# Two transformer layers with attention and routed feed-forward experts

A Trainium2 kernel in Tile, and a series of changes to it. Each change is traced through the code, then its result is given.

Layer 0 walks a Python list `items` of query blocks over sixteen units; each step issues scores for one item, scales the softmax weights of the item before on Pool, and transposes those of the item two before. `attend` pieces wait in `longs` and `shorts`, each group's `leave` writes its columns of the unit's `zT`, and `finish` projects `zT` into the resident `x`. Every second finished unit starts a token pair whose feed-forward steps are placed in `events` by a plan of step offsets, using single-buffered tiles of pool `side`; steps that the loop does not reach pass into `sides` for layer 1. `tc.manual_schedule(engines=order)` holds PE, Vector, Scalar and Pool to the order in which the code writes their instructions, so a tile's slot must be free before its next first write in that order. Layer 1 prepares a second attention from `xn2T` and sends tokens to experts through DRAM rows.

## The inputs

The reference program's inputs, by name, type and shape:

~~~text
L0_attn_x: float32 [2, 1024, 128]
L0_attn_Wq: float32 [16, 64, 128]
L0_attn_bq: float32 [16, 64]
L0_attn_Wk: float32 [16, 64, 128]
L0_attn_bk: float32 [16, 64]
L0_attn_Wv: float32 [16, 64, 128]
L0_attn_bv: float32 [16, 64]
L0_attn_proj: float32 [1024, 128]
L0_ffn_W: float32 [128, 128]
L0_ffn_Wp: float32 [32, 128]
L0_ffn_bp: float32 [32]
L0_ffn_sim: float32 [32, 4]
L0_ffn_temp: float32 [1]
L0_ffn_Wd0: float32 [1, 128]
L0_ffn_Wu0: float32 [128, 1]
L0_ffn_Wd1: float32 [2, 128]
L0_ffn_Wu1: float32 [128, 2]
L0_ffn_Wd2: float32 [4, 128]
L0_ffn_Wu2: float32 [128, 4]
L0_ffn_Wd3: float32 [8, 128]
L0_ffn_Wu3: float32 [128, 8]
L1_attn_W_k: float32 [128, 128]
L1_attn_W_v: float32 [128, 128]
L1_attn_W_o: float32 [128, 128]
L1_ffn_Wr1: float32 [128, 32]
L1_ffn_br1: float32 [32]
L1_ffn_Wr2: float32 [32, 8]
L1_ffn_br2: float32 [8]
L1_ffn_Ws1: float32 [128, 512]
L1_ffn_bs1: float32 [512]
L1_ffn_Ws2: float32 [512, 128]
L1_ffn_bs2: float32 [128]
L1_ffn_We1: float32 [8, 128, 512]
L1_ffn_be1: float32 [8, 512]
L1_ffn_We2: float32 [8, 512, 128]
L1_ffn_be2: float32 [8, 128]
~~~

## The kernel

This version passes the check below. Parts that the changes do not touch are left out, as marked.

~~~python
import math
from contextlib import ExitStack, contextmanager
import concourse.bass as bass
import concourse.tile as tile
from concourse import mybir
from concourse.masks import make_identity
from concourse._compat import with_exitstack
FP = mybir.dt.float32
AF = mybir.ActivationFunctionType
ALU = mybir.AluOpType
AX = mybir.AxisListType
P = 128
EPS = 1e-5
NEG = -1e30
@with_exitstack
def two_layers(ctx: ExitStack, tc: tile.TileContext, a: dict, out: bass.AP):
    nc = tc.nc
    V, S, G, T = nc.vector, nc.scalar, nc.gpsimd, nc.tensor
    B, SEQ, D = a["L0_attn_x"].shape
    H, DH, _ = a["L0_attn_Wq"].shape
    NC = H * DH // P
    NB = SEQ // P
    NT = B * NB
    TOK = B * SEQ
    NG = TOK // 512
    ranks = [a[f"L0_ffn_Wd{i}"].shape[0] for i in range(4)]
    roff = [sum(ranks[:i]) for i in range(4)]
    NR = sum(ranks)
    NP = a["L0_ffn_Wp"].shape[0]
    H1, DK = 16, 8
    NE, _, I = a["L1_ffn_We1"].shape
    NF = I // P
    NH = a["L1_ffn_Wr1"].shape[1]
    const = ctx.enter_context(tc.tile_pool(name="const", bufs=1))
    xnp = ctx.enter_context(tc.tile_pool(name="xnp", bufs=2))
    work = ctx.enter_context(tc.tile_pool(name="work", bufs=3))
    small = ctx.enter_context(tc.tile_pool(name="small", bufs=4))
    banks = {}
    @contextmanager
    def dealt(waits="pool", **tags):
        assert sum(n * size for n, size in tags.values()) == 8
        with tc.tile_pool(name="ps", bufs=1, space=bass.MemoryType.PSUM, reuse_waits=waits) as pool:
            banks.update(pool=pool, tags=tags)
            yield
    def bank(tag):
        n, size = banks["tags"][tag]
        return banks["pool"].tile([P, size, 512], FP, tag=tag, name=f"{tag}p", bufs=n)
    def big():
        return bank("big")
    def tr():
        return bank("tr").rearrange("p o (j q) -> p (o j) q", q=P)
    def acc():
        return bank("acc").rearrange("p o (j q) -> p (o j) q", q=P)
    def mm(o, lhsT, rhs, start=True, stop=True):
        T.matmul(o, lhsT=lhsT, rhs=rhs, start=start, stop=stop)
    def bcast(ap, axis, shape):
        return ap.unsqueeze(axis).to_broadcast(list(shape))
    x = const.tile([P, NT, D], FP, name="x")
# ... lines 59 to 62 left out
    ident = const.tile([P, P], FP, name="ident")
    make_identity(nc, ident)
    NS = (2 * SEQ + NE * (P - 1)) // P
    dram = ctx.enter_context(tc.tile_pool(name="dram", bufs=1, space=bass.MemoryType.DRAM))
    rows = [dram.tile([SEQ, D], FP, name=f"rows{b}") for b in range(B)]
    given = [dram.tile([NS * P, D], FP, name=f"given{b}") for b in range(B)]
    def rsqrt_parts(y, v, least, op):
        c = small.tile(list(v.shape), FP, tag="rsq", name="rsq")
        def bound():
            V.tensor_scalar(c, v, least, None, op)
        def guess():
            S.activation(y, c, AF.Ln)
            S.activation(y, y, AF.Exp, scale=-0.5)
        def refine():
            V.tensor_tensor(c, c, y, ALU.mult)
            V.tensor_tensor(c, c, y, ALU.mult)
            V.tensor_scalar(c, c, -0.5, 1.5, ALU.mult, ALU.add)
            V.tensor_tensor(y, y, c, ALU.mult)
        return bound, guess, refine
    def rsqrt(*of):
        for part in rsqrt_parts(*of):
            part()
    def layernorm_T():
        xnT = xnp.tile([P, TOK], FP, tag="xnT", name="xnT")
        for g in range(NG):
            mv = small.tile([P, 4, 2], FP, tag="mv", name="mv")
            for j in range(4):
                st = small.tile([P, V.BN_STATS_DIM], FP, tag="st", name="st")
                V.bn_stats(st, x[:, 4 * g + j, :])
                V.bn_aggr(mv[:, j, :], st)
            rstd = small.tile([P, 4], FP, tag="rstd", name="rstd")
            rsqrt(rstd, mv[:, :, 1], EPS, ALU.add)
            t = tr()
            for j in range(4):
                xn = work.tile([P, D], FP, tag="xn", name="xn")
# ... lines 98 to 103 left out
        return xnT
    def transposed(dst, src):
        n, m = src.shape
        t = tr()
        T.transpose(t[:m, 0, :n], src, ident[:n, :n])
        V.tensor_copy(dst, t[:m, 0, :n])
    wkT = const.tile([P, D], FP, name="wkT")
    m2 = const.tile([P, D], FP, name="m2")
    iota = const.tile([P, 1, NE], FP, name="iota")
    for e in range(NE):
        G.memset(iota[:, :, e : e + 1], float(NE - e))
    wr1 = const.tile([P, NH], FP, name="wr1")
    br1 = const.tile([NH, 1], FP, name="br1")
    wr2 = const.tile([NH, NE], FP, name="wr2")
    br2 = const.tile([P, 1, NE], FP, name="br2")
    be1 = const.tile([P, (NE + 1) * NF], FP, name="be1")
    be2 = const.tile([NE + 1, D], FP, name="be2")
    NQ = H1 // 4
    side_of = const.tile([P, 4], FP, name="side_of")
    pre = ExitStack()
    pp0 = pre.enter_context(tc.tile_pool(name="pre", bufs=1, side="right"))
    own = [pp0.tile([P, NB, H1, 32], FP, name="own0")]
    lT, rT = [[pp0.tile([P, SEQ], FP, name=f"{k}T0{g}") for g in range(2)] for k in "lr"]
    lT, rT = [lT], [rT]
    flat = lambda side, part: side.rearrange("p n h k -> p (n h) k")[:, :, part]
    def fill(side, eng):
        eng.memset(flat(side, slice(DK + 2, 32)), 0.0)
        eng.memset(flat(side, slice(DK + 2, DK + 3)), 1.0)
    def prepare(b, c, one, on, scratch):
        n = b * NB + 4 * c
        L = own[b][:, 4 * c : 4 * c + 4]
        w = {}
        def rows():
            qp = one()
            for j in range(4):
                mm(qp[:, j, :], xn2T[:, bass.ts(n + j, P)], wkT)
            q3 = qp.rearrange("p j (h k) -> p (j h) k", k=DK)
            (S.copy if on is S else V.tensor_copy)(flat(L, slice(0, DK)), q3)
            w["sq"] = scratch()
            G.tensor_tensor(w["sq"], flat(L, slice(0, DK)), flat(L, slice(0, DK)), ALU.mult)
        def squares():
            nsq = small.tile([P, 4 * H1], FP, tag="nsq", name="nsq", bufs=1)
            V.tensor_reduce(nsq, w["sq"], AX.X, ALU.add, negate=True)
            V.tensor_copy(flat(L, slice(DK, DK + 2)), bcast(nsq, 2, [P, 4 * H1, 2]))
        def turn(g, one=one, on=on):
            t = one()
            for j in range(4):
# ... lines 151 to 161 left out
    side = mid.enter_context(tc.tile_pool(name="side", bufs=1))
    W = NR + 4 + NP
    wall = side.tile([P, D + W], FP, name="wall")
    brow = side.tile([P, 1, W], FP, name="brow")
    wu = side.tile([P, 2, D], FP, name="wu")
    G.memset(wu, 0.0)
    downs = [side.tile([P, P], FP, name=f"down{i}") for i in range(2)]
# ... lines 169 to 171 left out
    with ExitStack() as l0:
        wp = l0.enter_context(tc.tile_pool(name="l0w", bufs=1))
        wqkvT = wp.tile([P, 3, H * DH], FP, name="wqkvT")
        RH = SEQ // H
        M2 = H // 2
        assert 2 * DH == P and 2 * RH == P and NC == NB and NB == 8
        proj = wp.tile([P, M2, D], FP, name="proj")
        bz = wp.tile([P, H], FP, name="bz")
        bqk = wp.tile([P, 2 * NC], FP, name="bqk")
        mask = wp.tile([P, SEQ], FP, name="mask")
# ... lines 182 to 188 left out
        qkv = l0.enter_context(tc.tile_pool(name="qkv", bufs=3))
        zp = l0.enter_context(tc.tile_pool(name="zp", bufs=3))
        early = l0.enter_context(ExitStack())
        early.enter_context(dealt(big=(2, 2), tr=(2, 1), acc=(2, 1)))
        stage = early.enter_context(tc.tile_pool(name="stage", bufs=1))
        nat = []
        for i, k in enumerate("qkv"):
            w = stage.tile([P, NC, D], FP, name=f"nat_{k}")
# ... lines 197 to 201 left out
        bnat = stage.tile([2 * NC, P], FP, name="bnat")
# ... lines 203 to 207 left out
        vnat = stage.tile([H, 2, DH], FP, name="vnat")
# ... lines 209 to 216 left out
        for k, src in names.items():
            raw[k] = stage.tile(list(src.shape), FP, name=f"raw_{k}")
            nc.gpsimd.dma_start(raw[k], src)
        raw["wd"] = stage.tile([NR, D], FP, name="raw_wd")
        raw["wu"] = stage.tile([P, P], FP, name="raw_wu")
# ... lines 222 to 229 left out
        simI = stage.tile([NP, 4 + NP], FP, name="simI")
        nc.gpsimd.dma_start(simI[:, :4], a["L0_ffn_sim"])
        bp = stage.tile([NP, 1], FP, name="bp")
        nc.gpsimd.dma_start(bp, a["L0_ffn_bp"].unsqueeze(1))
        temp = stage.tile([P, 1], FP, name="temp")
# ... lines 235 to 239 left out
        raw["be1"] = stage.tile([(NE + 1) * NF, P], FP, name="raw_be1")
# ... lines 241 to 245 left out
        xn2T = xnp.tile([P, TOK], FP, tag="xnT", name="xn2T")
# ... lines 247 to 253 left out
        def sides_of_rows():
            row = stage.tile([P, 4, 4, 32], FP, name="row")
# ... lines 256 to 264 left out
        def small_weights():
# ... lines 266 to 276 left out
            sq = stage.tile([NP, 4], FP, name="simsq")
            V.tensor_tensor(sq, sim, sim, ALU.mult)
            ones = stage.tile([NP, P], FP, name="ones")
# ... lines 280 to 282 left out
            colscale = stage.tile([P, 4], FP, name="colscale")
# ... lines 284 to 297 left out
            wvT = stage.tile([P, D], FP, name="wvT")
            woT = stage.tile([P, D], FP, name="woT")
            transposed(wvT, raw["wv"])
            transposed(woT, raw["wo"])
            bd = stage.tile([P, D], FP, name="bd")
            t = tr()
            mm(t[:, 0, :], wvT, wkT)
            V.tensor_scalar(bd, t[:, 0, :], 1.0 / math.sqrt(DK), None, ALU.mult)
            bd3 = bd.rearrange("p (h k) -> p h k", k=DK)
            G.affine_select(
# ... lines 308 to 313 left out
            )
            t = tr()
            mm(t[:, 0, :], bd, woT)
            V.tensor_copy(m2, t[:, 0, :])
        SC = 1.0 / math.sqrt(DH)
        def project(unit):
            b, c = divmod(unit["n"], NC)
            q = unit["q"] = qkv.tile([P, NB, 2, DH], FP, tag="q", name="q")
            k = unit["k"] = qkv.tile([P, SEQ], FP, tag="k", name="k")
            v = unit["v"] = qkv.tile([P, NB, P], FP, tag="v", name="v", bufs=4)
            cols = bass.ts(c, P)
            def heads(which, xs):
                t = acc().rearrange("p j q -> p (j q)")
                for hh in range(2):
                    hs = slice(hh * DH, (hh + 1) * DH)
                    mm(t[hs, :], wqkvT[:, which, c * P + hh * DH : c * P + (hh + 1) * DH], xs)
                return t
            def do_q(j, xs):
                t = heads(0, xs)
                S.activation(
                    q[:, 4 * j : 4 * j + 4].rearrange("p i r u -> p i u r"),
                    t.rearrange("p (i u r) -> p i u r", r=2, u=DH),
                    AF.Identity, bias=bqk[:, c : c + 1], scale=-SC,
                )
            def do_k(j, xs):
                t = heads(1, xs)
                V.tensor_scalar(k[:, bass.ts(j, 512)], t, bqk[:, NC + c : NC + c + 1], None, ALU.add)
            def do_v(j, xs):
                t = acc()
                for i in range(4):
                    for half in range(2):
                        hs = slice(half * DH, (half + 1) * DH)
                        mm(t[hs, i, :], xs[:, i * P + half * DH : i * P + (half + 1) * DH], wqkvT[:, 2, cols])
                S.copy(v[:, 4 * j : 4 * j + 4, :], t)
            out = []
            for f in (do_q, do_k, do_v):
                for j in range(SEQ // 512):
                    xs = xnT[:, b * SEQ + j * 512 : b * SEQ + (j + 1) * 512]
                    out.append(lambda f=f, j=j, xs=xs: f(j, xs))
            return out
        def scores(it):
            i, unit = it["i"], it["unit"]
            n = (i + 1) * P
            it["sc"] = [bank("sc").rearrange("p c q -> p (c q)")[:, :n] for hh in range(2)]
            for o in range(0, n, 512):
                w = min(512, n - o)
                for hh in range(2):
                    hs = slice(hh * DH, (hh + 1) * DH)
                    mm(
                        it["sc"][hh][:, o : o + w],
                        unit["q"][hs, i].rearrange("p r u -> p (r u)"), unit["k"][hs, o : o + w],
                    )
        def weigh(it):
            n = (it["i"] + 1) * P
            it["sum"] = small.tile([P, 2], FP, tag="sums", name="sums")
            it["p"] = []
            for hh in range(2):
                nmax = small.tile([P, 1], FP, tag="nmax", name="nmax")
                p = pp.tile([P, SEQ], FP, tag=f"p{hh}", name=f"p{hh}")
# ... lines 373 to 381 left out
        def divide(it):
            n = (it["i"] + 1) * P
            r = small.tile([P, 2], FP, tag="rz", name="rz")
            V.reciprocal(r, it["sum"])
            for hh in range(2):
                p = it["p"][hh]
                G.tensor_scalar(p[:, :n], p[:, :n], r[:, hh : hh + 1], SC, ALU.mult, ALU.mult)
        def flip(it, *heads):
            i, g = it["i"], it["i"] // 2
            group = it["group"]
            for hh in heads:
                if i % 2 == 0:
                    group["pT", hh] = tp.tile(
                        [P, 2 * g + 2, 2, 2, DH], FP, tag=f"pT{g}{hh}", name=f"pT{g}{hh}"
                    )
            t = bank("flip").rearrange("p r (j u) -> p r j u", u=DH)
            for k, hh in enumerate(heads):
                it["t", hh] = t[:, :, 4 * k : 4 * k + i + 1, :]
                for j in range(i + 1):
                    for r in range(2):
                        rs = slice(r * DH, (r + 1) * DH)
                        T.transpose(it["t", hh][:, r, j, :], it["p"][hh][rs, bass.ts(j, P)], ident[rs, rs])
        def keep(it, hh):
            i = it["i"]
            copy = (V.tensor_copy, S.copy)[hh]
            copy(
                it["group"]["pT", hh][:, : i + 1, i % 2].rearrange("p j r u -> p r j u"), it["t", hh]
            )
        def attend(group):
            g, unit = group["g"], group["unit"]
            v = unit["v"]
            z = zs[:, 256 * (g // 2) : 256 * (g // 2) + 256]
            def head(hh):
                for j in range(2 * g + 2):
                    i0 = max(0, j - 2 * g)
                    for r in range(2):
                        mm(
                            z[r * DH : (r + 1) * DH, hh * P + i0 * DH : (hh + 1) * P],
                            v[:, j, hh * DH : (hh + 1) * DH],
                            group["pT", hh][:, j, i0:, r, :],
                            start=j == 0, stop=j == 2 * g + 1,
                        )
            def leave():
                zT, c = unit["zT"], unit["n"] % NC
                V.tensor_tensor(
                    zT[:, :, :, 16 * g : 16 * g + 16].rearrange("p m h q -> p h q m"),
                    z.rearrange("p (h q m) -> p h q m", h=2, m=M2),
                    bz[:, 2 * c : 2 * c + 2].unsqueeze(2).unsqueeze(3).to_broadcast([P, 2, 16, M2]), ALU.add,
                )
                if g == 3:
                    ends.append(unit)
            if g < 2:
                return [lambda: (head(0), head(1), leave())]
            return [lambda: head(0), lambda: (head(1), leave())]
        def finish(unit):
            o2 = acc()
            n, zT = unit["n"], unit["zT"]
            for m in range(M2):
                for hh in range(2):
                    mm(
                        o2[hh * DH : (hh + 1) * DH, 0, :], zT[:, m, hh, :], proj[:, m, :],
                        start=m == 0, stop=m == M2 - 1,
                    )
            V.tensor_tensor(x[:, n, :], o2[:, 0, :], x[:, n, :], ALU.add)
        def measure(pair, j):
            st = small.tile([P, V.BN_STATS_DIM], FP, tag="st", name="st")
            V.bn_stats(st, x[:, pair["n0"] + j, :])
            V.bn_aggr(pair["mv"][:, j, :], st)
        def normed(pair, both):
            n0 = pair["n0"]
            def first():
                pair["mv"] = small.tile([P, 2, 2], FP, tag="mv2", name="mv2")
                measure(pair, 0)
            def start():
                measure(pair, 1)
                pair["rstd"] = small.tile([P, 2], FP, tag="rstd2", name="rstd2")
                pair["parts"] = rsqrt_parts(pair["rstd"], pair["mv"][:, :, 1], EPS, ALU.add)
                pair["parts"][0]()
            def guess():
                pair["parts"][1]()
            def end():
                pair["parts"][2]()
                xn = pair["xn"] = side.tile([P, 2, D], FP, tag="xn2", name="xn2", bufs=2)
                for j in range(2):
                    G.tensor_scalar(
                        xn[:, j, :], x[:, n0 + j, :], pair["mv"][:, j, 0:1], pair["rstd"][:, j : j + 1],
                        ALU.subtract, ALU.mult,
                    )
            return ([first] if both else []) + [start, guess, end]
        def turned(xs, dst):
            t = spare[0]()
            for j in range(xs.shape[1]):
                for half in range(2):
                    hs = slice(half * DH, (half + 1) * DH)
                    mm(t[hs, j, :], xs[:, j, hs], ident)
            spare[1](dst, t[:, : xs.shape[1], :].rearrange("p j q -> p (j q)"))
        def tokens(lhsT, rhs, n, tag):
            t = spare[0]().rearrange("p j q -> p (j q)").rearrange("p (t q) -> p t q", t=2)
            for j in range(2):
                for half in range(2):
                    hs = slice(half * DH, (half + 1) * DH)
                    mm(t[hs, j, :n], lhsT(j)[:, hs], rhs(j))
            o = side.tile([P, 2, n], FP, tag=tag, name=tag)
            spare[1](o, t[:, :, :n])
            return o
        s2 = [P, 2, 4]
        def feed_forward(n0):
            pair = {"n0": n0}
            pair["mv"] = small.tile([P, 2, 2], FP, tag="mv2", name="mv2")
            x2 = x[:, n0 : n0 + 2, :]
            def turn():
                xT = pair["xT"] = side.tile([P, 2 * P], FP, tag="xT", name="xT")
                turned(pair["xn"], xT)
            def project():
                pair["o"] = tokens(lambda j: pair["xT"][:, bass.ts(j, P)], lambda j: wall, D + W, "o")
            def split():
                o = pair["o"]
                G.tensor_tensor(x2, x2, o[:, :, :D], ALU.add)
                r = pair["r"] = side.tile([P, 2, W], FP, tag="r", name="r")
                G.tensor_tensor(r, o[:, :, D:], brow.to_broadcast([P, 2, W]), ALU.add)
                p2 = pair["p2"] = side.tile([P, 2, NP], FP, tag="p2", name="p2")
                G.tensor_tensor(p2, r[:, :, NR + 4 :], r[:, :, NR + 4 :], ALU.mult)
            def rank():
                red = pair["red"] = small.tile([P, 2], FP, tag="red2", name="red2")
                V.tensor_reduce(red, pair["p2"], AX.X, ALU.add)
                pair["norm"] = small.tile([P, 2], FP, tag="norm2", name="norm2")
                pair["parts"] = rsqrt_parts(pair["norm"], red, 1e-24, ALU.max)
                pair["parts"][0]()
            def guess_norm():
                pair["parts"][1]()
            def scale():
                pair["parts"][2]()
                lg = pair["lg"] = small.tile(s2, FP, tag="lg2", name="lg2")
                V.tensor_tensor(lg, pair["r"][:, :, NR : NR + 4], bcast(pair["norm"], 2, s2), ALU.mult)
            def order():
                lg = pair["lg"]
                top = small.tile([P, 2], FP, tag="top2", name="top2")
                hot = pair["hot"] = small.tile(s2, FP, tag="hot2", name="hot2")
                V.tensor_reduce(top, lg, AX.X, ALU.max)
                V.tensor_tensor(hot, lg, bcast(top, 2, s2), ALU.is_equal)
                V.tensor_tensor(lg, lg, bcast(top, 2, s2), ALU.subtract)
            def soften():
                S.activation(pair["lg"], pair["lg"], AF.Exp)
            def choose():
                red, hot, lg, r = pair["red"], pair["hot"], pair["lg"], pair["r"]
                V.tensor_tensor(hot, hot, iota[:, :, :4].to_broadcast(s2), ALU.mult)
# ... lines 528 to 532 left out
                V.tensor_tensor(hot, hot, bcast(red, 2, s2), ALU.mult)
            def weight():
                hot, r = pair["hot"], pair["r"]
                d = pair["d"] = downs[(n0 // 2) % 2]
                for e in range(4):
                    part = slice(roff[e], roff[e] + ranks[e])
# ... lines 539 to 542 left out
            def turn_down():
                dT = pair["dT"] = side.tile([P, P], FP, tag="dT", name="dT")
                turned(pair["d"].unsqueeze(1), dT)
            def up():
                pair["u"] = tokens(lambda j: pair["dT"], lambda j: wu[:, j, :], D, "u")
            def add():
                G.tensor_tensor(x2, x2, pair["u"], ALU.add)
            def turn_again():
                turned(pair["xn"], xn2T[:, n0 * P : (n0 + 2) * P])
            start, guess, end = normed(pair, False)
            first2, start2, guess2, end2 = normed(pair, True)
            plan = [
                (4, start), (5, guess), (6, end), (14, turn), (17, project), (17, split), (18, rank),
                (19, guess_norm), (20, scale), (22, order), (23, soften), (24, choose), (24, weight),
                (25, turn_down), (29, up), (29, add), (30, first2), (32, start2), (33, guess2), (34, end2),
                (37, turn_again),
            ]
            if n0 >= NT - 6:
                plan = [
                    (4, start), (5, guess), (6, end), (7, turn), (8, project), (8, split), (10, rank),
                    (11, guess_norm), (12, scale), (12, order), (13, soften), (14, choose), (14, weight),
                    (15, turn_down), (16, up), (16, add), (18, first2), (18, start2), (19, guess2), (20, end2),
                    (21, turn_again),
                ]
            if n0 >= NT - 4:
                plan = [(at - 2, f) for at, f in plan]
            firsts = (guess, turn, project, guess_norm, soften, turn_down, up, guess2, turn_again)
            return pair, [(at, f in firsts, f) for at, f in plan]
        def scratch():
            q = qkv.tile([P, NB, 2, DH], FP, tag="q", name="sq").rearrange("p i r u -> p (i r u)")
            return q[:, : 4 * H1 * DK].rearrange("p (n k) -> p n k", k=DK)
        def ahead():
            (rows0, squares0, turn0), (rows1, squares1, turn1) = [
                prepare(0, c, acc, S, scratch) for c in range(2)
            ]
            turns.extend([turn0, turn1])
            return [rows0, lambda: (squares0(), rows1()), lambda: (squares1(), turn0(0)())] + [
                turn1(0), turn0(1), turn1(1)
            ]
        units = [{"n": n} for n in range(B * NC)]
        for unit in units:
            groups = [{"g": g, "unit": unit} for g in range(NB // 2)]
            unit["items"] = [{"unit": unit, "group": groups[i // 2], "i": i} for i in range(NB)]
        items = []
        for n in range(-1, len(units)):
            for i in range(4):
                if n >= 0:
                    items.append(units[n]["items"][4 + i])
                if n + 1 < len(units):
                    items.append(units[n + 1]["items"][i])
        transposed(bz, vnat.rearrange("h r d -> h (r d)"))
        V.tensor_scalar(bz, bz, SC, None, ALU.mult)
        V.tensor_scalar(bqk[:, :NC], bqk[:, :NC], -SC, None, ALU.mult)
        small_weights()
        sides_of_rows()
        early.close()
        pp = l0.enter_context(tc.tile_pool(name="pp", bufs=3))
        tp = l0.enter_context(tc.tile_pool(name="tp", bufs=1))
        l0.enter_context(dealt(sc=(2, 2), flip=(1, 2), z=(1, 1), acc=(1, 1)))
        for piece in project(units[0]):
            piece()
        zs = bank("z")[:, 0, :]
        longs, shorts, later, ends = [], [], [], []
        LAG = 2
        order = {
            mybir.EngineType.PE, mybir.EngineType.DVE, mybir.EngineType.Activation, mybir.EngineType.Pool
        }
        l0.enter_context(tc.manual_schedule(engines=order))
        fill(own[0], G)
        n = 0
        events = {}
        turns = []
        pair = None
        while n < len(items) + LAG or longs or shorts or ends or later:
            it = items[n] if n < len(items) else None
            old = items[n - LAG] if LAG <= n < len(items) + LAG else None
            now = events.pop(n, [])
            if it and it["i"] == 0:
                u = it["unit"]["n"]
                it["unit"]["zT"] = zp.tile([P, M2, 2, RH], FP, tag="zT", name="zT")
                later += project(units[u + 1]) if u + 1 < len(units) else ahead()
            both = old and old["i"] < 4
            if old:
                flip(old, *range(1 + both))
                keep(old, 0)
            if 1 <= n <= len(items):
                divide(items[n - 1])
            if it:
                scores(it)
            if old:
                if not both:
                    flip(old, 1)
                keep(old, 1)
            for first, f in now:
                if first:
                    f()
            if it:
                weigh(it)
            for first, f in now:
                if not first:
                    f()
            if shorts and (not it or it["i"] >= 4):
                shorts.pop(0)()
            if longs and (not it or it["i"] < 4 or it["unit"] is units[-1]):
                longs.pop(0)()
            if ends and (not it or it["i"] == 2 or it["unit"] is units[-1]):
                unit = ends.pop(0)
                finish(unit)
                if unit["n"] % 2 == 0:
                    pair, plan = feed_forward(unit["n"])
                    events.setdefault(n + 6, []).append((False, lambda pair=pair: measure(pair, 0)))
                else:
                    for at, first, f in plan:
                        events.setdefault(n + at, []).append((first, f))
            elif later and not (it and it["i"] == 5):
                later.pop(0)()
            if old and old["i"] % 2:
                (longs if old["i"] >= 4 else shorts).extend(attend(old["group"]))
            n += 1
    sides = [e for at in sorted(events) for e in sorted(events[at], key=lambda e: not e[0])]
    def first_max(hot, top, l, red, shape):
        V.tensor_reduce(top, l, AX.X, ALU.max)
        V.tensor_tensor(hot, l, bcast(top, 2, shape), ALU.is_equal)
        V.tensor_tensor(hot, hot, iota[:, :, : shape[2]].to_broadcast(shape), ALU.mult)
        V.tensor_reduce(red, hot, AX.X, ALU.max)
        V.tensor_tensor(hot, hot, bcast(red, 2, shape), ALU.is_equal)
    s8 = [P, NB, NE]
    xnT1 = []
    shared = {}
    def route(b, one, rp, cst):
        n0 = b * NB
        r = {}
        shared.setdefault("rp", rp)
        new = lambda k, shape, dt=FP: r.setdefault(k, rp.tile(shape, dt, name=f"{k}_{b}"))
        tokens = lambda c: slice((n0 + 4 * c) * P, (n0 + 4 * c + 4) * P)
        def stats(c):
            mv = r["mv"] if c else new("mv", [P, NB, 2])
            for j in range(4 * c, 4 * c + 4):
                st = small.tile([P, V.BN_STATS_DIM], FP, tag="st", name="st")
                V.bn_stats(st, x[:, n0 + j, :])
                V.bn_aggr(mv[:, j, :], st)
        def bound():
            new("rstd", [P, NB])
            r["parts"] = rsqrt_parts(r["rstd"], r["mv"][:, :, 1], EPS, ALU.add)
            r["parts"][0]()
        def guess():
            r["parts"][1]()
        def refine():
            r["parts"][2]()
            new("xn", [P, NB, D])
        def normal(c):
            for j in range(4 * c, 4 * c + 4):
                G.tensor_scalar(
                    r["xn"][:, j, :], x[:, n0 + j, :], r["mv"][:, j, 0:1], r["rstd"][:, j : j + 1],
                    ALU.subtract, ALU.mult,
                )
# ... lines 699 to 702 left out
        def turn(c):
            if not xnT1:
                xnT1.append(xnp.tile([P, TOK], FP, tag="xnT", name="xnT1"))
            t = one()
            for j in range(4):
                T.transpose(t[:, j, :], r["xn"][:, 4 * c + j, :], ident)
            V.tensor_copy(xnT1[0][:, tokens(c)], t.rearrange("p j q -> p (j q)"))
        def hidden(c):
            t = one().rearrange("p j q -> p (j q)")
            mm(t[:NH, :], wr1, xnT1[0][:, tokens(c)])
            hT = r["hT"] = rp.tile([NH, 512], FP, tag="rh", name="rh", bufs=1)
            V.tensor_scalar(hT, t[:NH, :], br1, 0.0, ALU.add, ALU.max)
        def logits(c):
            t = one()
            lg = r["lg"] if c else new("lg", s8)
            for j in range(4):
                mm(t[:, j, :NE], r["hT"][:, bass.ts(j, P)], wr2)
            V.tensor_tensor(
                lg[:, 4 * c : 4 * c + 4, :], t[:, :, :NE], br2.to_broadcast([P, 4, NE]), ALU.add
            )
        def gates():
            lg, red = r["lg"], new("red", [P, NB])
            V.tensor_reduce(red, lg, AX.X, ALU.max)
            V.tensor_tensor(lg, lg, bcast(red, 2, s8), ALU.subtract)
        def soften():
            S.activation(r["lg"], r["lg"], AF.Exp)
        def divide():
            lg, red = r["lg"], r["red"]
            V.tensor_reduce(red, lg, AX.X, ALU.add)
            V.reciprocal(red, red)
            V.tensor_tensor(lg, lg, bcast(red, 2, s8), ALU.mult)
        def best():
            lg = r["lg"]
            first_max(new("hot0", s8), new("top0", [P, NB]), lg, r["red"], s8)
            V.scalar_tensor_tensor(
                lg.rearrange("p n e -> p (n e)"), r["hot0"].rearrange("p n e -> p (n e)"), -4.0,
                lg.rearrange("p n e -> p (n e)"), ALU.mult, ALU.add,
            )
        def second():
            first_max(new("hot1", s8), new("top1", [P, NB]), r["lg"], r["red"], s8)
            m = new("m", [P, NB + 1, NE])
            V.memset(m[:, NB:, :], 0.0)
            V.tensor_tensor(m[:, :NB, :], r["hot0"], r["hot1"], ALU.add)
        def rank():
            m = r["m"].rearrange("p n e -> p (n e)")
            t = one().rearrange("p j q -> p (j q)")[:, : (NB + 1) * NE]
            mm(t, cst["before"], m, stop=False)
            for s in range(1, NB + 1):
                mm(t[:, s * NE :], cst["ones"], m[:, : (NB + 1 - s) * NE], start=False, stop=s == NB)
            V.tensor_copy(new("rk", [P, NB + 1, NE]).rearrange("p n e -> p (n e)"), t)
# ... lines 753 to 765 left out
        def slots():
            at = new("at", [P, 2, NB])
            for k in range(2):
                V.tensor_tensor(r["cmp"], r[f"hot{k}"], r["rk"][:, :NB, :], ALU.mult)
                V.tensor_reduce(at[:, k, :], r["cmp"], AX.X, ALU.add)
            V.tensor_copy(new("idx", [P, 2, NB], mybir.dt.int32), at)
# ... lines 772 to 782 left out
        def numbers():
            ge = r["ge"]
            V.tensor_tensor(ge[:, :, :NS], ge[:, :, :NS], ge[:, :, 1:], ALU.subtract)
            less = new("less", [P, NC2])
            V.tensor_tensor(less, cst["token"].rearrange("p k n -> p (k n)"), r["place"], ALU.subtract)
            V.tensor_tensor(ge[:, :, :NS], ge[:, :, :NS], bcast(less, 2, [P, NC2, NS]), ALU.mult)
            new("hot", [P, NC2, P])
        def mark(i0):
            for i in range(i0, i0 + 4):
                V.tensor_scalar(
                    r["hot"][:, i, :], cst["lane"], r["place"][:, i : i + 1], None, ALU.is_equal
                )
        def table():
            t = one().rearrange("p j q -> p (j q)")[:, :NS]
            for i in range(NC2):
                mm(t, r["hot"][:, i, :], r["ge"][:, i, :NS], start=i == 0, stop=i == NC2 - 1)
            V.tensor_scalar(
                new("from", [P, NS], mybir.dt.int32), t, cst["token"][:, 0, 0:1], float(P), ALU.add, ALU.add
            )
        def fetch(q):
            xs = r.setdefault("xs", {})[q] = shared["rp"].tile([P, 4, D], FP, tag="xs", name="xs", bufs=3)
            for j in range(min(4, NS - 4 * q)):
                G.indirect_dma_start(
                    out=xs[:, j, :], out_offset=None, in_=rows[b][:, :],
                    in_offset=bass.IndirectOffsetOnAxis(ap=r["from"][:, 4 * q + j : 4 * q + j + 1], axis=0),
                )
        r["fetch"] = fetch
        def owners():
            g = new("own", [1, NS, NE - 1])
            V.tensor_tensor(
                g, bcast(cst["edge"][:1, 0, :NS], 2, [1, NS, NE - 1]),
                bcast(r["nt"][:1, 1:], 1, [1, NS, NE - 1]), ALU.is_ge,
            )
            e = new("owner", [1, NS])
            V.tensor_reduce(e, g, AX.X, ALU.add)
            V.tensor_scalar(new("row", [1, NS], mybir.dt.int32), e, float(EW), None, ALU.mult)
        def differ():
            V.tensor_tensor(r["top1"], r["top1"], r["top0"], ALU.subtract)
        def soften_two():
            S.activation(r["top1"], r["top1"], AF.Exp, scale=0.5)
        def weights():
            a0, a1 = r["top0"], r["top1"]
            V.tensor_scalar(a0, a1, 1.0, None, ALU.add)
            V.reciprocal(a0, a0)
            V.tensor_tensor(a1, a1, a0, ALU.mult)
# ... lines 828 to 832 left out
        def turn_weights(c):
            t = one()
            for j in range(4):
                T.transpose(t[: NE + 1, j, :], r["w9"][:, 4 * c + j, :], ident)
            V.tensor_copy(new(f"wt{c}", [NE + 1, 4, P]), t[: NE + 1])
        cut = lambda g, *of: [lambda c=c: g(c) for c in of]
        f = cut(stats, 0, 1) + [bound, guess, refine] + cut(normal, 0, 1)
        for c in range(2):
            f += [lambda c=c, g=g: g(c) for g in (turn, hidden, logits)]
        f += [gates, soften, divide, best, second, rank, place, slots, tiles, numbers]
        f += cut(mark, 0, 4, 8, 12) + [table, owners]
        f += [differ, soften_two, weights] + cut(turn_weights, 0, 1)
        return r, f
    spare[:] = tr, V.tensor_copy
    def aside():
        for _ in range(min(3, len(sides))):
            first, f = sides.pop(0)
            f()
            if first:
                return
    late = ctx.enter_context(tc.tile_pool(name="late", bufs=1))
    EW = I + NF * D + NF
    wx = late.tile([P, NE, EW], FP, name="wx")
    ws1 = late.tile([P, I], FP, name="ws1")
    ws2 = late.tile([P, NF, D], FP, name="ws2")
    cst = {
        k: late.tile(shape, FP, name=k) for k, shape in (
# ... lines 860 to 863 left out
    def constants():
# ... lines 865 to 873 left out
        )
        count = lambda t, pattern, base, step: G.iota(
            t, pattern=pattern, base=base, channel_multiplier=step, allow_small_or_imprecise_dtypes=True
        )
# ... lines 878 to 881 left out
    with ExitStack() as l1:
        lp = l1.enter_context(tc.tile_pool(name="l1", bufs=1))
        ep = l1.enter_context(tc.tile_pool(name="ep", bufs=3))
        own.append(lp.tile([P, NB, H1, 32], FP, name="own1"))
        fill(own[1], G)
        first = ExitStack()
        fq = first.enter_context(tc.tile_pool(name="first", bufs=1, side="right"))
        for k, sT in (("l", lT), ("r", rT)):
            sT[0] += [fq.tile([P, SEQ], FP, name=f"{k}T0{g}") for g in range(2, NQ)]
            sT.append([lp.tile([P, SEQ], FP, name=f"{k}T1{g}") for g in range(NQ)])
# ... lines 892 to 900 left out
        def weigh(it):
            b, g, half, tt = it["at"]
            e = ep.tile([P, 4, 512], FP, tag="e", name="e", bufs=2)
# ... lines 904 to 911 left out
        def gather(it):
# ... lines 913 to 921 left out
            if tt == NB - 1:
                cs = ep.tile([P, 4, P], FP, tag="cs", name="cs", bufs=2)
# ... lines 924 to 927 left out
        def settle(it, cs):
# ... lines 929 to 933 left out
            r = small.tile([P, 16, 1], FP, tag="rc", name="rc")
            V.reciprocal(r, t4[:, :, DK + 2 : DK + 3])
            if g == 0:
                ctxs[b, half] = ep.tile([P, 4, NQ, 4 * DK], FP, tag="ctx", name="ctx", bufs=2)
# ... lines 938 to 947 left out
            def turn():
                t = tr()
                for j in range(4):
                    T.transpose(t[:, j, :], cx[:, j].rearrange("p g k -> p (g k)"), ident)
                w["cT"] = ep.tile([P, 4, P], FP, tag="cT", name="cT", bufs=1)
                V.tensor_copy(w["cT"], t)
            def leave():
                o4 = tr()
                for j in range(4):
                    mm(o4[:, j, :], w["cT"][:, j, :], m2)
                n = b * NB + 4 * half
                V.tensor_tensor(x[:, n : n + 4, :], o4, x[:, n : n + 4, :], ALU.add)
# ... lines 960 to 962 left out
        for c in range(2):
            rows1, squares1, turn1 = prepare(
                1, c, tr, V, lambda: ep.tile([P, 4 * H1, DK], FP, tag="cs", name="sq", bufs=2)
# ... lines 966 to 975 left out
        def biases():
            V.tensor_copy(
                wx[:, :, I + NF * D :], be1[:, : NE * NF].rearrange("p (e f) -> p e f", e=NE)
            )
# ... lines 980 to 983 left out
        for n in range(len(items) + 4):
            if n == len(items) // 2 + 1:
                first.close()
                pre.close()
                r0 = ctx.enter_context(tc.tile_pool(name="r0", bufs=1, side="right"))
# ... lines 989 to 1009 left out
    with ExitStack() as f1:
        f1.enter_context(dealt(up=(4, 1), tr=(2, 1), acc=(2, 1)))
        fp = f1.enter_context(tc.tile_pool(name="f1", bufs=1))
        oview = out.rearrange("b (n p) e -> p (b n) e", p=P)
        hidden = f1.enter_context(tc.tile_pool(name="hidden", bufs=2))
# ... lines 1015 to 1020 left out
        def stage(job):
            if "g" not in job:
                row = nc.values_load(
                    routed[job["b"]]["row"][0:1, job["t"] : job["t"] + 1], engines=[mybir.EngineType.DVE],
                    min_val=0, max_val=(NE - 1) * EW, skip_runtime_bounds_check_because="it is a count of comparisons with NE - 1 experts",
                )
                w = job["w"] = fp.tile([P, EW], FP, tag="w", name="w", bufs=4)
                V.tensor_copy(w, wxf[:, bass.ds(row, EW)])
        def turn(job):
            if "g" not in job and job["t"] % 4 == 0:
# ... lines 1031 to 1035 left out
                xsT = returned["xsT"] = fp.tile([P, 4, P], FP, tag="xsT", name="xsT", bufs=2)
# ... lines 1037 to 1039 left out
        def up(job):
            if "g" in job:
                h = job["h"] = hidden.tile([P, NF, 512], FP, tag="h", name="h")
# ... lines 1043 to 1046 left out
            else:
                w = job["w"]
                h = job["h"] = hidden.tile([P, NF, P], FP, tag="hs", name="hs", bufs=3)
# ... lines 1050 to 1056 left out
        def down(job):
            h = job["h"]
            if "g" in job:
# ... lines 1060 to 1068 left out
                o = fp.tile([P, 4, D], FP, tag="out", name="out", bufs=2)
# ... lines 1070 to 1079 left out
            if t % 4 == 3 or t == NS - 1:
                q, n = t - t % 4, t % 4 + 1
                y = fp.tile([P, 4, D], FP, tag="y", name="y", bufs=3)
# ... lines 1083 to 1086 left out
        def fetch(b, j):
            y = returned[b, j] = fp.tile([P, 2, D], FP, tag="back", name="back", bufs=4)
            for k in range(2):
                G.indirect_dma_start(
                    out=y[:, k, :], out_offset=None, in_=given[b][:, :],
                    in_offset=bass.IndirectOffsetOnAxis(ap=routed[b]["idx"][:, k, j : j + 1], axis=0),
                )
        def combine(b, j):
            for k in range(2):
                V.scalar_tensor_tensor(
                    x[:, b * NB + j, :], returned[b, j][:, k, :], routed[b][f"top{k}"][:, j : j + 1],
                    x[:, b * NB + j, :], ALU.mult, ALU.add,
                )
# ... lines 1100 to 1102 left out
        NQS = -(-NS // 4)
# ... lines 1104 to 1134 left out
_INS = [
# ... lines 1136 to 1142 left out
def kernel(**inputs):
# ... lines 1144 to 1150 left out
    for name in _INS:
        v = _np.ascontiguousarray(inputs[name])
        arrays[f"in_{name}_dram"] = v
        args[name] = nc.dram_tensor(
# ... lines 1155 to 1157 left out
    out = nc.dram_tensor("out_0_dram", shape, _mybir.dt.from_np(_np.dtype("float32")), kind="ExternalOutput").ap()
# ... lines 1159 to 1163 left out
~~~

## The check

Each version is built for the chip and then run in the instruction-level simulator with its race detector on. The run must end, and the outputs must be finite and agree with the reference within bounds. A version can fail by a data race (a PSUM bank conflict among them), a semaphore race, a deadlock, NaN or inf, wrong values, a read of memory that it has not written, or a refusal by the build. The simulator fills memory that was never written with NaN and refuses most reads of bytes that still belong to an earlier tile. Tile gives a tile its slot at its first write; tiles of one tag take their slots in the order in which the code first writes them, while other ready work may be reordered; a deadlock over slots is found when the kernel is built.

## Change 1, to the kernel above

~~~diff
--- before.py
+++ after.py
@@ -428,7 +428,8 @@
                     z.rearrange("p (h q m) -> p h q m", h=2, m=M2),
                     bz[:, 2 * c : 2 * c + 2].unsqueeze(2).unsqueeze(3).to_broadcast([P, 2, 16, M2]), ALU.add,
                 )
-                if g == 3:
+                unit["left"] -= 1
+                if not unit["left"]:
                     ends.append(unit)
             if g < 2:
                 return [lambda: (head(0), head(1), leave())]
@@ -557,6 +558,13 @@
                 (25, turn_down), (29, up), (29, add), (30, first2), (32, start2), (33, guess2), (34, end2),
                 (37, turn_again),
             ]
+            if n0 == NT - 8:
+                plan = [
+                    (4, start), (5, guess), (6, end), (9, turn), (13, project), (13, split), (14, rank),
+                    (15, guess_norm), (16, scale), (18, order), (19, soften), (20, choose), (20, weight),
+                    (21, turn_down), (25, up), (25, add), (26, first2), (26, start2), (27, guess2), (28, end2),
+                    (29, turn_again),
+                ]
             if n0 >= NT - 6:
                 plan = [
                     (4, start), (5, guess), (6, end), (7, turn), (8, project), (8, split), (10, rank),
@@ -564,7 +572,6 @@
                     (15, turn_down), (16, up), (16, add), (18, first2), (18, start2), (19, guess2), (20, end2),
                     (21, turn_again),
                 ]
-            if n0 >= NT - 4:
                 plan = [(at - 2, f) for at, f in plan]
             firsts = (guess, turn, project, guess_norm, soften, turn_down, up, guess2, turn_again)
             return pair, [(at, f in firsts, f) for at, f in plan]
@@ -579,7 +586,7 @@
             return [rows0, lambda: (squares0(), rows1()), lambda: (squares1(), turn0(0)())] + [
                 turn1(0), turn0(1), turn1(1)
             ]
-        units = [{"n": n} for n in range(B * NC)]
+        units = [{"n": n, "left": NB // 2} for n in range(B * NC)]
         for unit in units:
             groups = [{"g": g, "unit": unit} for g in range(NB // 2)]
             unit["items"] = [{"unit": unit, "group": groups[i // 2], "i": i} for i in range(NB)]
@@ -588,8 +595,10 @@
             for i in range(4):
                 if n >= 0:
                     items.append(units[n]["items"][4 + i])
-                if n + 1 < len(units):
+                if n + 2 < len(units):
                     items.append(units[n + 1]["items"][i])
+        items += [units[-1]["items"][i] for i in (2, 3, 0, 1)]
+        tail = items.index(units[-2]["items"][4])
         transposed(bz, vnat.rearrange("h r d -> h (r d)"))
         V.tensor_scalar(bz, bz, SC, None, ALU.mult)
         V.tensor_scalar(bqk[:, :NC], bqk[:, :NC], -SC, None, ALU.mult)
@@ -617,10 +626,12 @@
             it = items[n] if n < len(items) else None
             old = items[n - LAG] if LAG <= n < len(items) + LAG else None
             now = events.pop(n, [])
-            if it and it["i"] == 0:
+            if it and "zT" not in it["unit"]:
                 u = it["unit"]["n"]
                 it["unit"]["zT"] = zp.tile([P, M2, 2, RH], FP, tag="zT", name="zT")
-                later += project(units[u + 1]) if u + 1 < len(units) else ahead()
+                later += project(units[u + 1]) if u + 1 < len(units) else []
+            if n == tail:
+                later += ahead()
             both = old and old["i"] < 4
             if old:
                 flip(old, *range(1 + both))
@@ -641,11 +652,11 @@
             for first, f in now:
                 if not first:
                     f()
-            if shorts and (not it or it["i"] >= 4):
+            if shorts and (it is None or it["i"] >= 4 or n >= tail):
                 shorts.pop(0)()
-            if longs and (not it or it["i"] < 4 or it["unit"] is units[-1]):
+            if longs and (it is None or it["i"] < 4 or n >= tail):
                 longs.pop(0)()
-            if ends and (not it or it["i"] == 2 or it["unit"] is units[-1]):
+            if ends and (it is None or it["i"] == 2 or n >= tail):
                 unit = ends.pop(0)
                 finish(unit)
                 if unit["n"] % 2 == 0:
~~~

The change moves the last unit's short items behind its long ones, counts finished groups in `unit["left"]`, retimes the last pairs' plans and queues `ahead()` at `tail`. Two things are to be checked: whether all four groups have written `zT` before `finish` reads it, and whether each pair's reads of single-buffered `r`, `o` and `dT` precede the next pair's writes in the issued order.

With `NB == 8` and two batches there are sixteen units, and `tail` is 116. Items 120 to 123 are unit 15's 4 to 7, and items 124 to 127 are its 2, 3, 0, 1. `LAG = 2` queues its groups 2, 3, 1 and 0 at n = 123, 125, 127 and 129. Their `leave` calls are issued at 125, 127, 128 and 130, the last because a non-empty `shorts` keeps the loop running. `unit["left"]` falls from 4 to zero at 130, and `ends` is tested after the pops, so `finish` follows all four writes of `zT`.

Units 9, 11, 13 and 15 finish at 89, 105, 118 and 130 and start pairs 8, 10, 12 and 14. `split` writes `r` at 102, 111, 124 and 136; `weight` ends its use at 109, 117 and 130. `o` is written by `project` and read by `split` within those same steps. `dT` is used over 110 to 114, 118 to 119 and 131 to 132, then from 143. Pair 6 ends with `r` at 97 and `dT` at 102. `sides` keeps the step order, so each of these three slots is free before its next first write.

Verdict: it passes the check.

Result: the version passed the check.

## Change 2, on top of change 1

~~~diff
--- before.py
+++ after.py
@@ -558,13 +558,6 @@
                 (25, turn_down), (29, up), (29, add), (30, first2), (32, start2), (33, guess2), (34, end2),
                 (37, turn_again),
             ]
-            if n0 == NT - 8:
-                plan = [
-                    (4, start), (5, guess), (6, end), (9, turn), (13, project), (13, split), (14, rank),
-                    (15, guess_norm), (16, scale), (18, order), (19, soften), (20, choose), (20, weight),
-                    (21, turn_down), (25, up), (25, add), (26, first2), (26, start2), (27, guess2), (28, end2),
-                    (29, turn_again),
-                ]
             if n0 >= NT - 6:
                 plan = [
                     (4, start), (5, guess), (6, end), (7, turn), (8, project), (8, split), (10, rank),
~~~

The change removes the separate plan for the pair at `n0 == NT - 8`, which then follows the general plan while later pairs keep the shortened, shifted one. Two things are to be checked: whether that pair's `turn_again` fills its columns of `xn2T` before `prepare` reads them, and whether its `weight` reads `r` before the next pair's `split` writes the same slot.

Unit 9 finishes at n = 89, so the general plan's `(37, turn_again)` lands at 126. The loop runs through n = 130, `ahead` prepares only batch 0, which is token tiles 0 to 7, and `prepare` for batch 1 is called after the loop. Columns 1024 to 1279 of `xn2T` come in time in the written order.

Unit 11 finishes at 105, and pair 10's plan is shifted by two, so its `split` stands at 105 + 6 = 111. Pair 8's `(24, choose), (24, weight)` stand at 89 + 24 = 113. Tag `r` has one slot, held by pair 8's tile until `weight`, which needs the `hot` that `choose` computes on Vector.

At 111 Pool stops at `G.tensor_tensor(r, o[:, :, D:]` for pair 10. Behind it in Pool's fixed order is `divide(items[111])`, issued at 112, which scales that item's `p`. At 113 `flip` transposes this `p` on PE, and `keep(old, 0)` copies the result on Vector ahead of `choose`. Pool waits for Vector, Vector for PE, and PE for Pool's `divide`. The one slot never comes free, so the build meets a deadlock.

Verdict: it deadlocks.

Result: the version deadlocked.

~~~text
DeadlockException: Deadlock detected!
Tile r_7358 (needed by I-7359, InstTensorTensor from kernel.py::502) is waiting for a slot of tag 'r' (without tag= or offset=, a tile's tag is its name) of pool 'side' (bufs=1); all of that tag's slots are held by r_7010.
If the tiles on a line above must be live at the same time, raise bufs= for their tag or give some of them another tag.
  line 1163, in kernel: with _tile.TileContext(nc) as tc:
~~~

## Change 3, on top of change 1

~~~diff
--- before.py
+++ after.py
@@ -337,7 +337,7 @@
                 )
             def do_k(j, xs):
                 t = heads(1, xs)
-                V.tensor_scalar(k[:, bass.ts(j, 512)], t, bqk[:, NC + c : NC + c + 1], None, ALU.add)
+                S.activation(k[:, bass.ts(j, 512)], t, AF.Identity, bias=bqk[:, NC + c : NC + c + 1])
             def do_v(j, xs):
                 t = acc()
                 for i in range(4):
@@ -428,8 +428,7 @@
                     z.rearrange("p (h q m) -> p h q m", h=2, m=M2),
                     bz[:, 2 * c : 2 * c + 2].unsqueeze(2).unsqueeze(3).to_broadcast([P, 2, 16, M2]), ALU.add,
                 )
-                unit["left"] -= 1
-                if not unit["left"]:
+                if g == 3:
                     ends.append(unit)
             if g < 2:
                 return [lambda: (head(0), head(1), leave())]
@@ -475,7 +474,7 @@
                 for half in range(2):
                     hs = slice(half * DH, (half + 1) * DH)
                     mm(t[hs, j, :], xs[:, j, hs], ident)
-            spare[1](dst, t[:, : xs.shape[1], :].rearrange("p j q -> p (j q)"))
+            S.copy(dst, t[:, : xs.shape[1], :].rearrange("p j q -> p (j q)"))
         def tokens(lhsT, rhs, n, tag):
             t = spare[0]().rearrange("p j q -> p (j q)").rearrange("p (t q) -> p t q", t=2)
             for j in range(2):
~~~

The change moves the copies in `do_k` and `turned` to the scalar engine and appends a unit to `ends` when group 3 leaves instead of when `unit["left"]` reaches zero. Two things are to be checked: whether `k` is completely written, bias included, before `scores` reads it, and whether every group's `leave` has written its part of `zT` before `finish` reads it.

`do_k` runs for j = 0 and 1, each call covering 512 of the 1024 columns of `k`. The Trainium skill's page "ScalarE: Activation LUTs" gives an ACTIVATE as func(scale * in + bias), so `AF.Identity` with the `bqk` column still adds the bias. Unit 15's two pieces leave `later` at n = 112 and 114, and its first `scores` is at 120. `k` is complete there.

Unit 15's items run 4 to 7 at 120 to 123, then 2, 3, 0, 1 at 124 to 127. Its groups leave in the order 2, 3, 1, 0, at 125, 127, 128 and 130, and each writes columns `16 * g : 16 * g + 16`. With `if g == 3:` the unit enters `ends` at 127. `n >= tail` holds, so `finish(unit)` is issued in that same step. Its matmuls read `zT[:, m, hh, :]`, all 64 columns, of which only 32 to 63 are written.

`zp` has three buffers for sixteen units, so columns 0 to 31 still belong to an earlier unit's `zT`, and the simulator refuses the read. A chip would project those stale values into `x[:, 15, :]`.

Verdict: it reads memory that it has not written, or goes out of bounds.

Result: the version read memory that it had not written, or went out of bounds.

~~~text
RuntimeError: Attempt to read data for sbuf tensor zT_7983 (id: 1144) accessed memory that's potentially conflicting with
  - zT_6125 (line 630, id: 890)
~~~

## Change 4, on top of change 1

~~~diff
--- before.py
+++ after.py
@@ -572,6 +572,7 @@
                     (15, turn_down), (16, up), (16, add), (18, first2), (18, start2), (19, guess2), (20, end2),
                     (21, turn_again),
                 ]
+            if n0 >= NT - 4:
                 plan = [(at - 2, f) for at, f in plan]
             firsts = (guess, turn, project, guess_norm, soften, turn_down, up, guess2, turn_again)
             return pair, [(at, f in firsts, f) for at, f in plan]
~~~

The change restores the condition `n0 >= NT - 4` on the two-step shift, so the pair at `NT - 6` runs its plan unshifted. Two things are to be checked: whether that pair's reads of `r`, `o` and `xn2` tiles precede the neighbouring pairs' reuse of those slots, and whether its `turn_again` fills its columns of `xn2T` before layer 1's `prepare` reads them.

Units 9, 11 and 13 finish at n = 89, 105 and 118, which start pairs 8, 10 and 12. Pair 8 keeps its own plan: `split` at 102 and `weight` at 109. Pair 10, unshifted, has `project` and `split` at 113 and `weight` at 119. Pair 12 satisfies `n0 >= NT - 4`, so its `split` is at 118 + 6 = 124. The single slot of `r` is thus used over 102 to 109, 113 to 119, and from 124. `o` is filled and emptied within 102, 113 and 124, as `project` is among `firsts`. The `xn2` tiles live over 107 to 110 (pair 6), 111 to 112 (pair 10), 117 to 118 (pair 8), 122 to 123 (pair 12) and 125 to 126 (pair 10), never more than one at once in two slots. No first write waits on a later read.

Pair 10's `(21, turn_again)` falls at 126, after its `end2` at 125. The loop runs through 130, because unit 15's last short group is popped there. `ahead` reads only token tiles 0 to 7, and `prepare` for batch 1 is called in layer 1. Columns 1280 to 1535 of `xn2T` are therefore written inside layer 0's loop, ahead of their readers.

Verdict: it passes the check.

Result: the version passed the check.
